# A change to a kernel

A Trainium2 kernel in raw Bass for eight cores. Each change is traced through the code before it is run; then its result is given, and at the end why.

## The inputs

From the reference program:

~~~python
kernel_name = 'mk_xattn_ffn_d1_seqx_r8_41d876'
~~~

The reference program's inputs, by name, type and shape, before any split over the cores:

~~~text
x: float32 [4, 256, 256]
ctx_1024: float32 [4, 256, 128]
L0_xattn_in_proj_w: float32 [256, 128]
L0_xattn_conv_w: float32 [256, 4]
L0_xattn_conv_b: float32 [256]
L0_xattn_x_proj_w: float32 [40, 256]
L0_xattn_dt_proj_w: float32 [256, 8]
L0_xattn_dt_proj_b: float32 [256]
L0_xattn_A_log: float32 [256, 16]
L0_xattn_D: float32 [256]
L0_ffn_wg: float32 [8, 256]
L0_ffn_gate_w: float32 [8, 256, 512]
L0_ffn_up_w: float32 [8, 256, 512]
L0_ffn_down_w: float32 [8, 512, 256]
L0_ffn_shared_gate_w: float32 [256, 512]
L0_ffn_shared_up_w: float32 [256, 512]
L0_ffn_shared_down_w: float32 [512, 256]
~~~

## The kernel

This version passes the check below. Parts that the changes do not touch are left out, as marked.

~~~python
from contextlib import ExitStack
import concourse.bass as bass
from concourse import mybir
F32 = mybir.dt.float32
F32R = mybir.dt.float32r
BF16 = mybir.dt.bfloat16
ALU = mybir.AluOpType
ACT = mybir.ActivationFunctionType
AX_X = mybir.AxisListType.X
P = 128
CORES = 8
B = 4
L = 256
OWN = 128
WIN = 2 * OWN
DM = 128
H = 256
KH = H // P
NS = 16
DR = 8
DC = 4
I = 512
IC = I // P
E = 8
EPS = 1e-5
BC = 2 * NS
SHARED = E
NG = 4
GROUPS = NS // NG
UNITS = [(k, g) for k in range(KH) for g in range(GROUPS)]
BLOCKS = WIN // P
KINDS = 3
GATE, UP, DOWN = range(KINDS)
TAP_ORDER = [(0, 1), (0, 2), (1, 1), (0, 3), (1, 2), (1, 3)]
MAT = KH * I
EXPERTS = [SHARED] + list(range(E))
STEPS = len(EXPERTS)
RAW = 8
SPLIT = 8
PLAIN_DOWNS = (1, 3, 5, 7)
RING = 3
FIRST_MATS = 3
assert IC * H == MAT and WIN == L and BLOCKS == 2
def use_order():
    order = []
    for i in range(STEPS + 2):
        if i < STEPS:
            order += [(i, GATE), (i, UP)]
        if i >= 2:
            order.append((i - 2, DOWN))
    return order
ORDER = use_order()
MATS = len(ORDER)
PLACE = {m: n for n, m in enumerate(ORDER)}
WHOLE = [PLACE[0, GATE], PLACE[0, UP]]
PLAIN = {PLACE[i, DOWN]: n for n, i in enumerate(PLAIN_DOWNS)}
SPLITS = [n for n in range(MATS) if n not in WHOLE and n not in PLAIN]
TURN = {n: j for j, n in enumerate(SPLITS)}
def highs_by(i):
    return min(len(SPLITS), SPLIT + sum(n <= PLACE[i, UP] + (i >= 2) for n in SPLITS))
def lows_of_hid(i):
    return sum(d not in PLAIN_DOWNS for d in range(i + 1))
HI_IN_UNIT = [1, 0, 1, 0, 0, 0, 1, 0]
C_CTX = 0
C_INW = C_CTX + DC - 1 + WIN
C_TAPS = C_INW + H
C_CONVB = C_TAPS + KH * DC
C_FIRST = C_CONVB + KH
C_XPW = C_FIRST
C_IDENT = C_XPW + KH * BC
C_LIVE = C_IDENT + P
C_ALOG = C_LIVE + 1
C_D = C_ALOG + KH * NS
C_RANK = C_D + KH
C_WG = C_RANK + E
C_END = C_WG + KH * E
T_DT, T_X, T_BIAS, T_END = range(0, 4 * H, H)
def build(nc, xz, xo, params, dt_w, weights, c_wire, out):
    with ExitStack() as stack:
        def sb(name, shape, dt=F32):
            return stack.enter_context(nc.sbuf_tensor(name, shape, dt))
        def sem(name):
            return stack.enter_context(nc.semaphore(name))
        par = sb("par", [P, C_END])
        dtw = sb("dtw", [DR, T_END])
        xz_sb = sb("xz_sb", [P, KH, H])
        xo_sb = sb("xo_sb", [P, H])
# ... lines 88 to 95 left out
        xp_w = par[:, C_XPW:C_IDENT].rearrange("p (k c) -> p k c", k=KH)
        ident = par[:, C_IDENT:C_LIVE]
        live = par[:, C_LIVE:C_ALOG]
        a_log = par[:, C_ALOG:C_D]
# ... lines 100 to 102 left out
        filler = sb("filler", [P, I], BF16)
        eps = sb("eps", [P, 1])
        ones_row = sb("ones_row", [1, P])
        live_half = sb("live_half", [P, 1])
        a_neg = sb("a_neg", [P, KH * NS])
        d_half = sb("d_half", [P, KH])
        diag_d = sb("diag_d", [P, KH, P])
        conv = sb("conv", [P, KH, WIN])
        tanh_u = sb("tanh_u", [P, KH, WIN])
        u2 = sb("u2", [P, KH, WIN])
        step_map = sb("step_map", [P, KH, H])
        c_rows = sb("c_rows", [NS, OWN])
        c_all = sb("c_all", [P, NS, OWN])
        b_t = sb("b_t", [P, BLOCKS, NS])
# ... lines 117 to 126 left out
        stats = sb("stats", [P, 2 * KH, 6])
        mv = sb("mv", [P, KH + 1, 2])
        neg_half_v = sb("neg_half_v", [P, KH + 1])
        lnv = sb("lnv", [P, KH + 1])
        rstd = sb("rstd", [P, KH + 1])
        nr = sb("nr", [P, KH + 1])
        root = sb("root", [P, KH + 1])
        half_root = sb("half_root", [P, KH])
        shift = sb("shift", [P, KH])
        whole_shift = sb("whole_shift", [P, KH])
        neg_mean = sb("neg_mean", [P, KH])
        z = sb("z", [P, KH, OWN])
        gate2 = sb("gate2", [P, KH, OWN])
        gate_t = sb("gate_t", [P, H])
        tanh_z = sb("tanh_z", [P, KH, OWN])
        xo_sum = sb("xo_sum", [P, 1])
        y_sum = sb("y_sum", [P, KH])
        sum0 = sb("sum0", [P, 1])
        mean = sb("mean", [P, 1])
        half_scale = sb("half_scale", [P, 1])
        x1 = sb("x1", [P, H])
        xc = sb("xc", [P, H])
        xc_t = sb("xc_t", [P, KH, P])
        xc_hi = sb("xc_hi", [P, KH, P], F32R)
        xc_lo = sb("xc_lo", [P, KH, P], F32R)
# ... lines 152 to 154 left out
        both = sb("both", [P, E])
        wts = sb("wts", [P, E + 1])
        def flat(buf, i):
            return buf[:, :, :].rearrange("p n t -> p (n t)")[:, i * I:(i + 1) * I]
# ... lines 159 to 165 left out
        ps_drive = [stack.enter_context(nc.psum_tensor(f"drives{i}", [P, 2 * I], F32)) for i in range(2)]
        bank = [ps_drive[i // 2][:, i % 2 * I:(i % 2 + 1) * I] for i in range(4)]
        bank += [stack.enter_context(nc.psum_tensor(f"bank{i}", [P, I], F32))[:, :] for i in range(4, 8)]
        ps_conv = bank[0:2]
        ps_xdbl = bank[0]
        ps_map = bank[2].rearrange("p (k c) -> p k c", k=KH)
        ps_ut = [bank[at][:, from_col:from_col + BLOCKS * P].rearrange("p (b c) -> p b c", b=BLOCKS)
                 for at, from_col in ((1, 0), (5, H))]
        ps_gt = bank[5][:, H:]
        ps_filler = bank[3]
        ps_step = [bank[at][:, 0:BLOCKS * P].rearrange("p (b c) -> p b c", b=BLOCKS) for at in (4, 7)]
        ps_c = bank[4]
        ps_y = [bank[5], bank[6]]
        ps_bt = bank[6][:, H:H + BLOCKS * NS]
        ps_delta = bank[6:8]
        ps_xct = bank[2:4]
        ps_logits = bank[3][:, 0:E]
# ... lines 183 to 190 left out
        par_in, par2_in, dtw_in = sem("par_in"), sem("par2_in"), sem("dtw_in")
# ... lines 192 to 196 left out
        whole_in = [sem(f"whole_in{m}") for m in (GATE, UP)]
        out_stored = sem("out_stored")
        filler_set, eps_set, ones_set, zeros_set = sem("filler_set"), sem("eps_set"), sem("ones_set"), sem("zeros_set")
        live_done, map_made, map_done = sem("live_done"), sem("map_made"), sem("map_done")
        a_exp_done, a_neg_done = sem("a_exp_done"), sem("a_neg_done")
        d_half_done, diag_d_done = sem("d_half_done"), sem("diag_d_done")
        xin_done, tap0_done = sem("xin_done"), sem("tap0_done")
        taps_done = [sem(f"taps_done{k}") for k in range(KH)]
        tanh_u_done, u_done = sem("tanh_u_done"), sem("u_done")
        xdbl_done, bt_done, ut_done = sem("xdbl_done"), sem("bt_done"), sem("ut_done")
        c_rows_done, c_copied = sem("c_rows_done"), sem("c_copied")
        b_t_done, half_diag_done, diag_b_done = sem("b_t_done"), sem("half_diag_done"), sem("diag_b_done")
        dtp_done, abs_done, exp_done, step_w_done, ln_done = sem("dtp_done"), sem("abs_done"), sem("exp_done"), sem("step_w_done"), sem("ln_done")
        q_done, t_done, delta_done, du_done, turned_done = sem("q_done"), sem("t_done"), sem("delta_done"), sem("du_done"), sem("turned_done")
# ... lines 211 to 213 left out
        zstats_link, zmv_done, zn_link, z_done = sem("zstats_link"), sem("zmv_done"), sem("zn_link"), sem("z_done")
        vneg_done, shift_done, tanh_z_done, gate2_done = sem("vneg_done"), sem("shift_done"), sem("tanh_z_done"), sem("gate2_done")
        root_done, lnv_done, rstd_done = sem("root_done"), sem("lnv_done"), sem("rstd_done")
        gt_done, gate_t_done = sem("gt_done"), sem("gate_t_done")
        xo_sum_done, gated_y_done, sum0_done, mean_done = sem("xo_sum_done"), sem("gated_y_done"), sem("sum0_done"), sem("mean_done")
        xc_done, xc_stats_done, mv_done, var_done = sem("xc_done"), sem("xc_stats_done"), sem("mv_done"), sem("var_done")
        xct_done, xc_hi_done, xc_lo_done, xc_t_done, x1_done = sem("xct_done"), sem("xc_hi_done"), sem("xc_lo_done"), sem("xc_t_done"), sem("x1_done")
        post_link, half_scale_done = sem("post_link"), sem("half_scale_done")
        logits_done, shifted_done, prob_done = sem("logits_done"), sem("shifted_done"), sem("prob_done")
# ... lines 223 to 230 left out
        def _(sp):
            sp.dma_start(par[:, 0:C_FIRST], params[:, 0:C_FIRST]).then_inc(par_in, 16)
            sp.dma_start(dtw[:, :], dt_w).then_inc(dtw_in, 16)
            sp.dma_start(par[:, C_FIRST:], params[:, C_FIRST:]).then_inc(par2_in, 16)
            sp.dma_start(xo_sb[:, :], xo).then_inc(xo_in, 16)
            sp.dma_start(xz_sb[:, :, :], xz.rearrange("(k p) h -> p k h", p=P)).then_inc(xz_in, 16)
            for n, (i, m) in enumerate(ORDER):
                if n == FIRST_MATS:
                    sp.wait_ge(c_rows_done, 1)
                    sp.dma_start(c_wire, c_rows[:, :]).then_inc(c_sent, 16)
                    sp.wait_ge(c_sent, 16)
# ... lines 242 to 259 left out
        def _(pe):
            def keep_warm(count, bank_of=ps_filler, cols=I):
                for _ in range(count):
                    nc.tensor.matmul(bank_of[:, 0:cols], filler[:, 0:P], filler[:, 0:cols], start=True, stop=True)
            pe.wait_ge(filler_set, 1)
            keep_warm(8)
            pe.wait_ge(par_in, 16)
            for k in range(KH):
                nc.tensor.matmul(ps_conv[k][:, 0:DC - 1 + WIN], in_w[:, k * P:(k + 1) * P], ctx,
# ... lines 269 to 276 left out
                for b in range(BLOCKS):
                    nc.tensor.matmul(ps_step[k][:, b, :], ones_row[:, :], dtw[0:1, T_BIAS + k * P:T_BIAS + (k + 1) * P],
                                     start=(b == 0), stop=False, skip_group_check=True)
            for k, j in TAP_ORDER:
                pe.wait_ge(taps_done[k], j)
                keep_warm(2, cols=3 * P)
            def turn_u(k):
                for b in range(BLOCKS):
                    mm = nc.tensor.transpose(ps_ut[k][:, b, :], u2[:, k, b * P:(b + 1) * P], ident)
                mm.then_inc(ut_done, 1)
            def add_step(k, half):
                for b in range(BLOCKS):
                    mm = nc.tensor.matmul(ps_step[k][:, b, :], u2[:, half, b * P:(b + 1) * P], step_map[:, half, k * P:(k + 1) * P],
                                          start=False, stop=(half == KH - 1), skip_group_check=True)
                return mm
            pe.wait_ge(map_done, 1)
            pe.wait_ge(u_done, 1)
            add_step(0, 0)
            add_step(1, 0)
            pe.wait_ge(u_done, KH)
            add_step(0, 1).then_inc(dtp_done, 1)
            pe.wait_ge(par2_in, 16)
            for b in range(BLOCKS):
                for k in range(KH):
                    mm = nc.tensor.matmul(ps_bt[:, b * NS:(b + 1) * NS], u2[:, k, b * P:(b + 1) * P], xp_w[:, k, NS:],
                                          start=(b == 0 and k == 0), stop=(k == KH - 1), skip_group_check=True)
            mm.then_inc(bt_done, 1)
            add_step(1, 1).then_inc(dtp_done, 1)
            for k in range(KH):
                mm = nc.tensor.matmul(ps_xdbl[0:NS, 0:OWN], xp_w[:, k, 0:NS], u2[:, k, OWN:], start=(k == 0), stop=(k == KH - 1))
            mm.then_inc(xdbl_done, 1)
            turn_u(0)
            turn_u(1)
            keep_warm(2)
            for step in (exp_done, q_done, t_done):
                pe.wait_ge(step, 1)
                keep_warm(2)
            def turn_delta(k):
                pe.wait_ge(delta_done, k + 1)
                pe.wait_ge(b_t_done, 1)
                for b in range(BLOCKS):
                    mm = nc.tensor.transpose(ps_delta[k][:, b * P:(b + 1) * P], delta_t[:, k, b, :], ident)
                mm.then_inc(turned_done, 1)
# ... lines 320 to 335 left out
            def skip(k):
                nc.tensor.matmul(ps_y[k][:, 0:P], u2[:, k, OWN:], diag_d[:, k, :], start=True, stop=False,
                                 skip_group_check=True)
            def add_states(u):
                k, g = UNITS[u]
                pe.wait_ge(*((part_done, u + 1) if u < len(UNITS) - 1 else (last_part_done, 1)))
                for n in range(NG):
                    mm = nc.tensor.matmul(ps_y[k][:, 0:P], part[u % 2][:, n, :], ident, start=False,
                                          stop=(g == GROUPS - 1 and n == NG - 1), is_transpose=True, skip_group_check=True)
                mm.then_inc(y_done, 1)
# ... lines 346 to 370 left out
            pe.wait_ge(scan_done, len(UNITS))
            keep_warm(3)
            add_states(len(UNITS) - 1)
            keep_warm(1)
            pe.wait_ge(gated_y_done, KH)
            keep_warm(2)
            for k in range(KH):
                pe.wait_ge(xc_done, k + 1)
                nc.tensor.transpose(ps_xct[k][:, 0:P], xc[:, k * P:(k + 1) * P], ident).then_inc(xct_done, 1)
            def logits():
                pe.wait_ge(xc_t_done, KH)
                for k in range(KH):
                    mm = nc.tensor.matmul(ps_logits, xc_t[:, k, :], wg[:, k, :], start=(k == 0), stop=(k == KH - 1))
                mm.then_inc(logits_done, 1)
            def project_whole(m):
                pe.wait_ge(whole_in[m], 16)
                for k in range(KH):
                    pe.wait_ge(xc_t_done, k + 1)
                    mm = nc.tensor.matmul((ps_gate if m == GATE else ps_up)[0], xc_t[:, k, :], w_whole[m][:, k * I:(k + 1) * I],
                                          start=(k == 0), stop=(k == KH - 1))
                mm.then_inc(mat_used, 1)
            def project(i, m):
# ... lines 393 to 396 left out
                if i >= 2:
                    pe.wait_ge(*((gated_done, i - 1) if m == GATE else (hid_done, i - 1)))
                elif m == UP:
                    pe.wait_ge(x1_done, 1)
                todo = [(x, w, k) for x, w in [(xc_hi, w_hi), (xc_lo, w_hi), (xc_hi, w_lo)] for k in range(KH)]
                for t, (x, w, k) in enumerate(todo):
                    if i == 1 and m == GATE and w is w_hi:
# ... lines 404 to 420 left out
            def down_plain(i):
                pe.wait_ge(down_in[PLAIN_DOWNS.index(i)], 16)
                pe.wait_ge(hid_hi_done, i + 1)
                for c in range(IC):
                    mm = nc.tensor.matmul(ps_out, hid_hi[i % 2][:, c, :].bitcast(F32),
                                          w_down[PLAIN_DOWNS.index(i)][:, c * H:(c + 1) * H],
                                          start=False, stop=False, skip_group_check=True)
                mm.then_inc(mat_used, 1)
# ... lines 429 to 462 left out
        def _(act):
            def split_hi(j):
                act.wait_ge(w_in[j % RAW], 16 * (j // RAW + 1))
                if j >= SPLIT:
                    act.wait_ge(mat_used, SPLITS[j - SPLIT] + 1)
                nc.scalar.copy(w_hi[j % SPLIT][:, :], w_raw[j % RAW][:, :]).then_inc(w_hi_done, 1)
            def variance_log(at):
                nc.scalar.activation(lnv[:, at], mv[:, at, 1], ACT.Ln, bias=eps[:, :]).then_inc(lnv_done, 1)
            def inverse_root(at, count):
                act.wait_ge(lnv_done, count)
                nc.scalar.activation(rstd[:, at], lnv[:, at], ACT.Exp, scale=-0.5).then_inc(rstd_done, 1)
            def tables(name):
                act.preload_act_table_set(name)
# ... lines 476 to 479 left out
                nc.scalar.activation(conv[:, k, :], ps_conv[k][:, 0:WIN], ACT.Identity, bias=conv_b[:, k:k + 1],
                                     scale=taps[:, k, 0:1]).then_inc(tap0_done, 1)
            act.wait_ge(map_made, 1)
            nc.scalar.mul(step_map[:, :, :], ps_map, 0.5).then_inc(map_done, 1)
            for k in range(KH):
                act.wait_ge(taps_done[k], DC - 1)
                nc.scalar.activation(tanh_u[:, k, :], conv[:, k, :], ACT.Tanh, scale=0.5).then_inc(tanh_u_done, 1)
                if k == 0:
                    act.wait_ge(xo_in, 16)
                    nc.scalar.activation(result[:, :], xo_sb[:, :], ACT.Identity, accum_out=xo_sum[:, :]).then_inc(xo_sum_done, 1)
            tables("natural_log_exp_and_others")
            act.wait_ge(par2_in, 16)
            nc.scalar.activation(a_neg[:, :], a_log, ACT.Exp).then_inc(a_exp_done, 1)
            def step_size(k):
                act.wait_ge(dtp_done, k + 1)
                nc.scalar.activation(step_abs[:, k, :, :], ps_step[k], ACT.Abs).then_inc(abs_done, 1)
            def step_exp(k):
                act.wait_ge(abs_done, k + 1)
                nc.scalar.activation(step_e[:, k, :, :], step_abs[:, k, :, :], ACT.Exp, scale=-1.0).then_inc(exp_done, 1)
            def step_1e(k):
                act.wait_ge(exp_done, k + 1)
                nc.scalar.activation(step_w[:, k, :, :], step_e[:, k, :, :], ACT.Identity, bias=1.0).then_inc(step_w_done, 1)
            def step_log(k):
                act.wait_ge(exp_done, k + 1)
                nc.scalar.activation(step_ln[:, k, :, :], step_e[:, k, :, :], ACT.Ln, bias=1.0).then_inc(ln_done, 1)
# ... lines 505 to 525 left out
            for u, (k, g) in enumerate(UNITS):
# ... lines 527 to 533 left out
                    act.wait_ge(zmv_done, 1)
                    variance_log(slice(0, KH))
                    inverse_root(slice(0, KH), 1)
                if u == 2:
                    tables("exp_and_others")
                if u == GROUPS:
                    act.wait_ge(shift_done, 2)
                    act.wait_ge(xz_in, 16)
                    for half in range(KH):
                        nc.scalar.activation(tanh_z[:, half, :], xz_sb[:, half, 0:OWN], ACT.Tanh, bias=shift[:, half:half + 1],
                                             scale=half_root[:, half:half + 1]).then_inc(tanh_z_done, 1)
                    for half in range(KH):
                        nc.scalar.activation(z[:, half, :], xz_sb[:, half, 0:OWN], ACT.Identity, bias=whole_shift[:, half:half + 1],
                                             scale=root[:, half:half + 1]).then_inc(z_done, 1)
                if u == len(UNITS) - 2:
                    act.wait_ge(gt_done, 1)
                    nc.scalar.mul(gate_t[:, :], ps_gt, 0.5).then_inc(gate_t_done, 1)
            act.wait_ge(c_in[GROUPS - 1], 16)
            nc.scalar.copy(ps_c, c_all[:, NS - NG:, :].rearrange("p n t -> p (n t)")).then_inc(c_copied, 1)
            tables("natural_log_exp_and_others")
            while split < SPLIT:
                split_hi(split)
                split += 1
            for k in range(KH):
# ... lines 558 to 588 left out
        def _(pool):
# ... lines 590 to 592 left out
                ins = nc.gpsimd.memset(decay[i][:, :, 0:1], 0.0)
            ins.then_inc(zeros_set, 1)
            pool.wait_ge(par2_in, 16)
            nc.gpsimd.tensor_scalar(live_half[:, :], live, 0.5, None, ALU.mult).then_inc(live_done, 1)
            nc.gpsimd.tensor_scalar(d_half[:, :], d_skip, 0.5, None, ALU.mult).then_inc(d_half_done, 1)
            pool.wait_ge(d_half_done, 1)
            nc.gpsimd.tensor_tensor(diag_d[:, :, :], ident.unsqueeze(1).to_broadcast([P, KH, P]),
# ... lines 600 to 602 left out
            def z_root():
# ... lines 604 to 611 left out
                pool.wait_ge(zn_link, 3)
                nc.gpsimd.tensor_tensor(r, c, y, ALU.mult).then_inc(root_done, 1)
                pool.wait_ge(root_done, 1)
                nc.gpsimd.tensor_scalar(half_root[:, :], r, 0.5, None, ALU.mult).then_inc(zn_link, 1)
                pool.wait_ge(zn_link, 4)
                nc.gpsimd.tensor_tensor(shift[:, :], neg_mean[:, :], half_root[:, :], ALU.mult).then_inc(shift_done, 1)
                nc.gpsimd.tensor_tensor(whole_shift[:, :], neg_mean[:, :], r, ALU.mult).then_inc(shift_done, 1)
            def b_diagonals(first, some):
                for b in range(BLOCKS):
                    ins = nc.gpsimd.tensor_tensor(diag_b[:, b, first:first + some, :],
                                                  ident.unsqueeze(1).to_broadcast([P, some, P]),
                                                  b_t[:, b, first:first + some].unsqueeze(2).to_broadcast([P, some, P]), ALU.mult)
                return ins
            def split_lo(j, cols=MAT, at=0):
                nc_cols = slice(at, at + cols)
                pool.wait_ge(w_hi_done, j + 1)
                return nc.gpsimd.tensor_tensor(w_lo[j % SPLIT][:, nc_cols], w_raw[j % RAW][:, nc_cols],
                                               w_hi[j % SPLIT][:, nc_cols].bitcast(F32), ALU.subtract)
            def parts(u):
                k, g = UNITS[u]
                pool.wait_ge(c_in[g], 16)
                pool.wait_ge(scan_done, u + 1)
                if u >= 2:
                    pool.wait_ge(y_done, u - 1)
                nc.gpsimd.tensor_tensor(part[u % 2][:, :, :], state[u % RING][:, :, OWN:],
                                        c_all[:, g * NG:(g + 1) * NG, :], ALU.mult).then_inc(part_done, 1)
            def gate_of_z():
                pool.wait_ge(z_done, KH)
                pool.wait_ge(tanh_z_done, KH)
                nc.gpsimd.tensor_tensor(gate2[:, :, :], tanh_z[:, :, :], z[:, :, :], ALU.mult).then_inc(gate2_done, 1)
            pool.wait_ge(b_t_done, 1)
            b_diagonals(0, NG // 2).then_inc(half_diag_done, 1)
# ... lines 644 to 660 left out
        def _(dve):
            links = {}
            def link(ins, chain):
                links[chain.name] = links.get(chain.name, 0) + 1
                ins.then_inc(chain, 1)
                dve.wait_ge(chain, links[chain.name])
# ... lines 667 to 680 left out
            for k in range(KH):
                ins = nc.vector.bn_stats(stats[:, k, :], xz_sb[:, k, :])
            ins.then_inc(zstats_link, 1)
            dve.wait_ge(bt_done, 1)
            dve.wait_ge(live_done, 1)
            nc.vector.tensor_scalar(b_t[:, 0, :], ps_bt[:, 0:NS], live_half[:, :], None, ALU.mult)
            nc.vector.tensor_scalar(b_t[:, 1, :], ps_bt[:, NS:], 0.5, None, ALU.mult).then_inc(b_t_done, 1)
            def step_sum(k):
                dve.wait_ge(exp_done, k + 1)
                nc.vector.scalar_tensor_tensor(out=ps_step[k], in0=ps_step[k], scalar=0.0,
                                               in1=step_e[:, k, :, :], op0=ALU.max, op1=ALU.add).then_inc(q_done, 1)
            def step_rest(k):
                dve.wait_ge(step_w_done, k + 1)
                dve.wait_ge(q_done, k + 1)
                nc.vector.scalar_tensor_tensor(out=ps_step[k], in0=step_w[:, k, :, :], scalar=-1.0,
                                               in1=ps_step[k], op0=ALU.add, op1=ALU.subtract).then_inc(t_done, 1)
            def step_total(k):
                dve.wait_ge(ln_done, k + 1)
                dve.wait_ge(t_done, k + 1)
                nc.vector.tensor_tensor(delta_t[:, k, :, :], step_ln[:, k, :, :], ps_step[k],
                                        ALU.subtract).then_inc(delta_done, 1)
            def step_u(k):
                dve.wait_ge(ut_done, k + 1)
                dve.wait_ge(delta_done, k + 1)
                nc.vector.scalar_tensor_tensor(out=du_t[:, k, :, :], in0=ps_ut[k], scalar=0.5,
                                               in1=delta_t[:, k, :, :], op0=ALU.mult, op1=ALU.mult).then_inc(du_done, 1)
# ... lines 707 to 714 left out
            def last_parts():
                u = len(UNITS) - 1
                dve.wait_ge(c_copied, 1)
                dve.wait_ge(scan_done, u + 1)
                dve.wait_ge(y_done, u - 1)
                nc.vector.tensor_tensor(part[u % 2][:, :, :], state[u % RING][:, :, OWN:],
                                        ps_c.rearrange("p (n t) -> p n t", n=NG), ALU.mult).then_inc(last_part_done, 1)
            def gated_y(k):
                at = slice(k * P, (k + 1) * P)
                dve.wait_ge(y_done, (k + 1) * GROUPS)
                nc.vector.scalar_tensor_tensor(out=ps_y[k][:, 0:P], in0=ps_y[k][:, 0:P], scalar=1.0, in1=gate_t[:, at],
                                               op0=ALU.mult, op1=ALU.mult, accum_out=y_sum[:, k:k + 1]).then_inc(gated_y_done, 1)
            def first_scan(half):
                some = slice(half * NG // 2, (half + 1) * NG // 2)
                dve.wait_ge(*((drive_done, 1) if half else (half_drive_done, 1)))
                dve.wait_ge(*((decay_done, 1) if half else (half_decay_done, 1)))
                ins = nc.vector.tensor_tensor_scan(state[0][:, some, :].rearrange("p n t -> p (n t)"),
                                                   decay[0][:, some, :].rearrange("p n t -> p (n t)"),
                                                   ps_drive[1][:, half * I:(half + 1) * I], 0.0, ALU.mult, ALU.add)
                if half:
                    ins.then_inc(scan_done, 1)
            step_sum(0)
            dve.wait_ge(xdbl_done, 1)
            nc.vector.tensor_scalar(c_rows[:, :], ps_xdbl[0:NS, 0:OWN], 0.5, None, ALU.mult).then_inc(c_rows_done, 1)
            step_rest(0)
            step_total(0)
            step_u(0)
# ... lines 742 to 744 left out
            for k in range(KH):
                ins = nc.vector.bn_aggr(mv[:, k, :], stats[:, k, :])
            ins.then_inc(zmv_done, 1)
            dve.wait_ge(zeros_set, 1)
            first_scan(0)
            dve.wait_ge(zmv_done, 1)
            nc.vector.tensor_scalar(neg_mean[:, :], mv[:, 0:KH, 0], -1.0, None, ALU.mult)
            nc.vector.tensor_scalar(neg_half_v[:, 0:KH], mv[:, 0:KH, 1], EPS, -0.5, ALU.add, ALU.mult).then_inc(vneg_done, 1)
            step_total(1)
            step_u(1)
            first_scan(1)
# ... lines 756 to 761 left out
                    dve.wait_ge(xo_sum_done, 1)
                    nc.vector.tensor_scalar(sum0[:, :], y_sum[:, 0:1], xo_sum[:, :], None, ALU.add).then_inc(sum0_done, 1)
            last_parts()
            gated_y(1)
            dve.wait_ge(gated_y_done, KH)
            dve.wait_ge(sum0_done, 1)
            nc.vector.tensor_scalar(mean[:, :], y_sum[:, 1:2], sum0[:, :], 1.0 / H, ALU.add, ALU.mult).then_inc(mean_done, 1)
            dve.wait_ge(mean_done, 1)
            for k in range(KH):
                at = slice(k * P, (k + 1) * P)
                nc.vector.scalar_tensor_tensor(out=xc[:, at], in0=ps_y[k][:, 0:P], scalar=mean[:, :], in1=xo_sb[:, at],
                                               op0=ALU.subtract, op1=ALU.add).then_inc(xc_done, 1)
            for k in range(KH):
                dve.wait_ge(xc_done, k + 1)
                nc.vector.bn_stats(stats[:, KH + k, :], xc[:, k * P:(k + 1) * P]).then_inc(xc_stats_done, 1)
            dve.wait_ge(xc_stats_done, KH)
            nc.vector.bn_aggr(mv[:, KH, :], stats[:, KH:, :]).then_inc(mv_done, 1)
            dve.wait_ge(mv_done, 1)
            nc.vector.tensor_scalar(neg_half_v[:, KH:KH + 1], mv[:, KH, 1:2], EPS, -0.5, ALU.add, ALU.mult).then_inc(var_done, 1)
            for k in range(KH):
                at = slice(k * P, (k + 1) * P)
                ins = nc.vector.tensor_tensor(x1[:, at], ps_y[k][:, 0:P], xo_sb[:, at], ALU.add)
            ins.then_inc(x1_done, 1)
            y, v, c = rstd[:, KH:], neg_half_v[:, KH:], nr[:, KH:]
            dve.wait_ge(var_done, 1)
            dve.wait_ge(rstd_done, 2)
# ... lines 788 to 796 left out
            def route(ins):
                link(ins, route_link)
# ... lines 799 to 846 left out
                    nc.vector.tensor_tensor(hid_lo[(i - 1) % 2][:, :, :],
                                            ps_hid[(i - 1) % 2].rearrange("p (c t) -> p c t", c=IC),
                                            hid_hi[(i - 1) % 2][:, :, :].bitcast(F32), ALU.subtract).then_inc(hid_lo_done, 1)
            dve.wait_ge(x1_done, 1)
            dve.wait_ge(mat_used, MATS)
            nc.vector.tensor_tensor(result[:, :], ps_out, x1[:, :], ALU.add).then_inc(result_done, 1)
def kernel(x, ctx_1024, L0_xattn_in_proj_w, L0_xattn_conv_w, L0_xattn_conv_b, L0_xattn_x_proj_w,
           L0_xattn_dt_proj_w, L0_xattn_dt_proj_b, L0_xattn_A_log, L0_xattn_D, L0_ffn_wg, L0_ffn_gate_w,
           L0_ffn_up_w, L0_ffn_down_w, L0_ffn_shared_gate_w, L0_ffn_shared_up_w, L0_ffn_shared_down_w):
    import numpy as np
    import concourse.bacc as bacc
    from concourse.bass_utils import run_bass_kernel_spmd
    def halves(a):
        a = np.asarray(a).reshape(-1, P, int(np.prod(np.shape(a)[1:], dtype=int)))
        return a.transpose(1, 0, 2).reshape(P, -1)
    xp = np.concatenate([np.asarray(L0_xattn_x_proj_w)[DR + NS:].T, np.asarray(L0_xattn_x_proj_w)[DR:DR + NS].T], axis=1)
    gate = np.concatenate([np.asarray(L0_ffn_gate_w), np.asarray(L0_ffn_shared_gate_w)[None]])
    up = np.concatenate([np.asarray(L0_ffn_up_w), np.asarray(L0_ffn_shared_up_w)[None]])
    down = np.concatenate([np.asarray(L0_ffn_down_w), np.asarray(L0_ffn_shared_down_w)[None]])
    weights = np.ascontiguousarray(
        np.stack([np.stack([halves(gate[e]), halves(up[e]), halves(down[e])]) for e in range(E + 1)]))
    dt_w = np.zeros((DR, T_END), np.float32)
    dt_w[:, T_DT:T_DT + H] = np.asarray(L0_xattn_dt_proj_w).T
    dt_w[:, T_X:T_X + H] = np.asarray(L0_xattn_x_proj_w)[:DR]
    dt_w[0, T_BIAS:T_BIAS + H] = np.asarray(L0_xattn_dt_proj_b)
    x, ctx_1024 = np.asarray(x), np.asarray(ctx_1024)
    in_maps = []
    for core in range(CORES):
        batch, half = divmod(core, 2)
        own = slice(half * OWN, (half + 1) * OWN)
        other = slice((1 - half) * OWN, (2 - half) * OWN)
        window = np.zeros((DM, DC - 1 + WIN), np.float32)
        seen = ctx_1024[batch, :(half + 1) * OWN].T
        window[:, DC - 1 + WIN - seen.shape[1]:] = seen
        params = np.concatenate([
            window, np.asarray(L0_xattn_in_proj_w).T, halves(L0_xattn_conv_w), halves(L0_xattn_conv_b),
            halves(xp), np.eye(P, dtype=np.float32), np.full((P, 1), half, np.float32),
            halves(L0_xattn_A_log), halves(L0_xattn_D),
            np.tile(np.arange(E, 0, -1, dtype=np.float32), (P, 1)), halves(np.asarray(L0_ffn_wg).T)], axis=1)
        in_maps.append({
            "xz": np.ascontiguousarray(np.concatenate([x[batch][:, own], x[batch][:, other]], axis=1)),
            "xo": np.ascontiguousarray(x[batch, own]),
            "params": np.ascontiguousarray(params),
            "dt_w": dt_w,
            "weights": weights,
        })
    nc = bacc.Bacc("TRN2", target_bir_lowering=False, num_devices=CORES)
    args = [nc.dram_tensor(name, a.shape, mybir.dt.from_np(a.dtype), kind="ExternalInput").ap()
            for name, a in in_maps[0].items()]
    args.append(nc.dram_tensor("c_wire", (NS, OWN), F32, kind="Internal").ap())
    args.append(nc.dram_tensor("out", (OWN, H), F32, kind="ExternalOutput").ap())
    build(nc, *args)
    result = run_bass_kernel_spmd(nc, in_maps, core_ids=list(range(CORES)))
    return np.concatenate([result.results[core]["out"] for core in range(CORES)]).reshape(B, L, H)
~~~

## The check

Each version is built for the chip and then run in the instruction-level simulator with its race detector on. The run must end, and the outputs must be finite and agree with the reference within bounds. A version can fail by a data race, a semaphore race, a deadlock, NaN or inf, wrong values, a read of memory that it has not written, or a refusal by the build. The simulator fills memory that was never written with NaN and refuses most reads of bytes that still belong to an earlier tile. The race detector takes semaphore waits and drains, with what follows from them, as order. Queue order serves between TensorE's matmuls and transposes, except in the row-tile case below; on another engine it does not order a compute instruction's write after an earlier compute instruction's read, whatever the distance. It also counts as data races, when nothing orders them, two engines on one PSUM bank and 32-partition quadrant, reads included; two matmuls from different row tiles of one tiling mode into one bank and quadrant; and two Pool instructions in which different Q7 cores both read or both write the same 16 partitions, the cores being counted from each operand's start partition. A wait on an engine's compute instruction covers its earlier compute instructions. Most reads of SBUF or PSUM bytes last written under another tensor's name are refused, padding included.

## Change 1, to the kernel above

~~~diff
--- before.py
+++ after.py
@@ -53,14 +53,17 @@
 MATS = len(ORDER)
 PLACE = {m: n for n, m in enumerate(ORDER)}
 WHOLE = [PLACE[0, GATE], PLACE[0, UP]]
+SENT_LATE = 3
 PLAIN = {PLACE[i, DOWN]: n for n, i in enumerate(PLAIN_DOWNS)}
 SPLITS = [n for n in range(MATS) if n not in WHOLE and n not in PLAIN]
 TURN = {n: j for j, n in enumerate(SPLITS)}
+FETCH = sorted(range(MATS), key=lambda n: n + (SENT_LATE - 0.5 if n in PLAIN else 0))
 def highs_by(i):
     return min(len(SPLITS), SPLIT + sum(n <= PLACE[i, UP] + (i >= 2) for n in SPLITS))
 def lows_of_hid(i):
     return sum(d not in PLAIN_DOWNS for d in range(i + 1))
-HI_IN_UNIT = [1, 0, 1, 0, 0, 0, 1, 0]
+HI_IN_UNIT = [0, 0, 0, 1, 0, 0, 1, 0]
+HI_FIRST = 5
 C_CTX = 0
 C_INW = C_CTX + DC - 1 + WIN
 C_TAPS = C_INW + H
@@ -103,14 +106,13 @@
         filler = sb("filler", [P, I], BF16)
         eps = sb("eps", [P, 1])
         ones_row = sb("ones_row", [1, P])
-        live_half = sb("live_half", [P, 1])
         a_neg = sb("a_neg", [P, KH * NS])
         d_half = sb("d_half", [P, KH])
         diag_d = sb("diag_d", [P, KH, P])
         conv = sb("conv", [P, KH, WIN])
         tanh_u = sb("tanh_u", [P, KH, WIN])
         u2 = sb("u2", [P, KH, WIN])
-        step_map = sb("step_map", [P, KH, H])
+        step_map = sb("step_map", [P, KH, KH, P + NS])
         c_rows = sb("c_rows", [NS, OWN])
         c_all = sb("c_all", [P, NS, OWN])
         b_t = sb("b_t", [P, BLOCKS, NS])
@@ -131,9 +133,7 @@
         rstd = sb("rstd", [P, KH + 1])
         nr = sb("nr", [P, KH + 1])
         root = sb("root", [P, KH + 1])
-        half_root = sb("half_root", [P, KH])
         shift = sb("shift", [P, KH])
-        whole_shift = sb("whole_shift", [P, KH])
         neg_mean = sb("neg_mean", [P, KH])
         z = sb("z", [P, KH, OWN])
         gate2 = sb("gate2", [P, KH, OWN])
@@ -142,10 +142,9 @@
         xo_sum = sb("xo_sum", [P, 1])
         y_sum = sb("y_sum", [P, KH])
         sum0 = sb("sum0", [P, 1])
-        mean = sb("mean", [P, 1])
+        mean_down = sb("mean_down", [P, 1])
         half_scale = sb("half_scale", [P, 1])
         x1 = sb("x1", [P, H])
-        xc = sb("xc", [P, H])
         xc_t = sb("xc_t", [P, KH, P])
         xc_hi = sb("xc_hi", [P, KH, P], F32R)
         xc_lo = sb("xc_lo", [P, KH, P], F32R)
@@ -173,10 +172,11 @@
                  for at, from_col in ((1, 0), (5, H))]
         ps_gt = bank[5][:, H:]
         ps_filler = bank[3]
-        ps_step = [bank[at][:, 0:BLOCKS * P].rearrange("p (b c) -> p b c", b=BLOCKS) for at in (4, 7)]
+        ps_step_b = bank[4][:, 0:BLOCKS * (P + NS)].rearrange("p (b c) -> p b c", b=BLOCKS)
+        ps_bt = ps_step_b[:, :, P:]
+        ps_step = [ps_step_b[:, :, 0:P], bank[7][:, 0:BLOCKS * P].rearrange("p (b c) -> p b c", b=BLOCKS)]
         ps_c = bank[4]
         ps_y = [bank[5], bank[6]]
-        ps_bt = bank[6][:, H:H + BLOCKS * NS]
         ps_delta = bank[6:8]
         ps_xct = bank[2:4]
         ps_logits = bank[3][:, 0:E]
@@ -197,13 +197,13 @@
         whole_in = [sem(f"whole_in{m}") for m in (GATE, UP)]
         out_stored = sem("out_stored")
         filler_set, eps_set, ones_set, zeros_set = sem("filler_set"), sem("eps_set"), sem("ones_set"), sem("zeros_set")
-        live_done, map_made, map_done = sem("live_done"), sem("map_made"), sem("map_done")
+        b_cols_done, map_made, map_done = sem("b_cols_done"), sem("map_made"), sem("map_done")
         a_exp_done, a_neg_done = sem("a_exp_done"), sem("a_neg_done")
         d_half_done, diag_d_done = sem("d_half_done"), sem("diag_d_done")
         xin_done, tap0_done = sem("xin_done"), sem("tap0_done")
         taps_done = [sem(f"taps_done{k}") for k in range(KH)]
         tanh_u_done, u_done = sem("tanh_u_done"), sem("u_done")
-        xdbl_done, bt_done, ut_done = sem("xdbl_done"), sem("bt_done"), sem("ut_done")
+        xdbl_done, ut_done = sem("xdbl_done"), sem("ut_done")
         c_rows_done, c_copied = sem("c_rows_done"), sem("c_copied")
         b_t_done, half_diag_done, diag_b_done = sem("b_t_done"), sem("half_diag_done"), sem("diag_b_done")
         dtp_done, abs_done, exp_done, step_w_done, ln_done = sem("dtp_done"), sem("abs_done"), sem("exp_done"), sem("step_w_done"), sem("ln_done")
@@ -216,7 +216,7 @@
         root_done, lnv_done, rstd_done = sem("root_done"), sem("lnv_done"), sem("rstd_done")
         gt_done, gate_t_done = sem("gt_done"), sem("gate_t_done")
         xo_sum_done, gated_y_done, sum0_done, mean_done = sem("xo_sum_done"), sem("gated_y_done"), sem("sum0_done"), sem("mean_done")
-        xc_done, xc_stats_done, mv_done, var_done = sem("xc_done"), sem("xc_stats_done"), sem("mv_done"), sem("var_done")
+        x1_stats_done, mv_done, var_done = sem("x1_stats_done"), sem("mv_done"), sem("var_done")
         xct_done, xc_hi_done, xc_lo_done, xc_t_done, x1_done = sem("xct_done"), sem("xc_hi_done"), sem("xc_lo_done"), sem("xc_t_done"), sem("x1_done")
         post_link, half_scale_done = sem("post_link"), sem("half_scale_done")
         logits_done, shifted_done, prob_done = sem("logits_done"), sem("shifted_done"), sem("prob_done")
@@ -234,8 +234,9 @@
             sp.dma_start(par[:, C_FIRST:], params[:, C_FIRST:]).then_inc(par2_in, 16)
             sp.dma_start(xo_sb[:, :], xo).then_inc(xo_in, 16)
             sp.dma_start(xz_sb[:, :, :], xz.rearrange("(k p) h -> p k h", p=P)).then_inc(xz_in, 16)
-            for n, (i, m) in enumerate(ORDER):
-                if n == FIRST_MATS:
+            for at, n in enumerate(FETCH):
+                i, m = ORDER[n]
+                if at == FIRST_MATS:
                     sp.wait_ge(c_rows_done, 1)
                     sp.dma_start(c_wire, c_rows[:, :]).then_inc(c_sent, 16)
                     sp.wait_ge(c_sent, 16)
@@ -262,7 +263,7 @@
                 for _ in range(count):
                     nc.tensor.matmul(bank_of[:, 0:cols], filler[:, 0:P], filler[:, 0:cols], start=True, stop=True)
             pe.wait_ge(filler_set, 1)
-            keep_warm(8)
+            keep_warm(10)
             pe.wait_ge(par_in, 16)
             for k in range(KH):
                 nc.tensor.matmul(ps_conv[k][:, 0:DC - 1 + WIN], in_w[:, k * P:(k + 1) * P], ctx,
@@ -277,40 +278,33 @@
                 for b in range(BLOCKS):
                     nc.tensor.matmul(ps_step[k][:, b, :], ones_row[:, :], dtw[0:1, T_BIAS + k * P:T_BIAS + (k + 1) * P],
                                      start=(b == 0), stop=False, skip_group_check=True)
-            for k, j in TAP_ORDER:
-                pe.wait_ge(taps_done[k], j)
-                keep_warm(2, cols=3 * P)
+            for k in range(KH):
+                pe.wait_ge(taps_done[k], DC - 1)
+                keep_warm(2 - k, cols=3 * P)
             def turn_u(k):
                 for b in range(BLOCKS):
                     mm = nc.tensor.transpose(ps_ut[k][:, b, :], u2[:, k, b * P:(b + 1) * P], ident)
                 mm.then_inc(ut_done, 1)
             def add_step(k, half):
+                cols = P + NS if k == 0 else P
                 for b in range(BLOCKS):
-                    mm = nc.tensor.matmul(ps_step[k][:, b, :], u2[:, half, b * P:(b + 1) * P], step_map[:, half, k * P:(k + 1) * P],
-                                          start=False, stop=(half == KH - 1), skip_group_check=True)
+                    mm = nc.tensor.matmul((ps_step[1] if k else ps_step_b)[:, b, :], u2[:, half, b * P:(b + 1) * P],
+                                          step_map[:, half, k, 0:cols], start=False, stop=(half == KH - 1), skip_group_check=True)
                 return mm
             pe.wait_ge(map_done, 1)
+            pe.wait_ge(b_cols_done, 1)
             pe.wait_ge(u_done, 1)
             add_step(0, 0)
-            add_step(1, 0)
             pe.wait_ge(u_done, KH)
             add_step(0, 1).then_inc(dtp_done, 1)
             pe.wait_ge(par2_in, 16)
-            for b in range(BLOCKS):
-                for k in range(KH):
-                    mm = nc.tensor.matmul(ps_bt[:, b * NS:(b + 1) * NS], u2[:, k, b * P:(b + 1) * P], xp_w[:, k, NS:],
-                                          start=(b == 0 and k == 0), stop=(k == KH - 1), skip_group_check=True)
-            mm.then_inc(bt_done, 1)
-            add_step(1, 1).then_inc(dtp_done, 1)
             for k in range(KH):
                 mm = nc.tensor.matmul(ps_xdbl[0:NS, 0:OWN], xp_w[:, k, 0:NS], u2[:, k, OWN:], start=(k == 0), stop=(k == KH - 1))
             mm.then_inc(xdbl_done, 1)
+            add_step(1, 0)
+            add_step(1, 1).then_inc(dtp_done, 1)
             turn_u(0)
             turn_u(1)
-            keep_warm(2)
-            for step in (exp_done, q_done, t_done):
-                pe.wait_ge(step, 1)
-                keep_warm(2)
             def turn_delta(k):
                 pe.wait_ge(delta_done, k + 1)
                 pe.wait_ge(b_t_done, 1)
@@ -371,12 +365,21 @@
             pe.wait_ge(scan_done, len(UNITS))
             keep_warm(3)
             add_states(len(UNITS) - 1)
+            def turn_x1(k):
+                pe.wait_ge(x1_done, k + 1)
+                nc.tensor.matmul(ps_xct[k][:, 0:P], x1[:, k * P:(k + 1) * P], ident, start=True, stop=False, is_transpose=True,
+                                 skip_group_check=True)
+            def centre(k):
+                pe.wait_ge(mean_done, 1)
+                nc.tensor.matmul(ps_xct[k][:, 0:P], mean_down[:, :].to_broadcast([P, P]), ident, start=False, stop=True,
+                                 skip_group_check=True).then_inc(xct_done, 1)
+            turn_x1(0)
             keep_warm(1)
             pe.wait_ge(gated_y_done, KH)
-            keep_warm(2)
-            for k in range(KH):
-                pe.wait_ge(xc_done, k + 1)
-                nc.tensor.transpose(ps_xct[k][:, 0:P], xc[:, k * P:(k + 1) * P], ident).then_inc(xct_done, 1)
+            keep_warm(1)
+            centre(0)
+            turn_x1(1)
+            centre(1)
             def logits():
                 pe.wait_ge(xc_t_done, KH)
                 for k in range(KH):
@@ -397,7 +400,7 @@
                 if i >= 2:
                     pe.wait_ge(*((gated_done, i - 1) if m == GATE else (hid_done, i - 1)))
                 elif m == UP:
-                    pe.wait_ge(x1_done, 1)
+                    pe.wait_ge(x1_done, KH)
                 todo = [(x, w, k) for x, w in [(xc_hi, w_hi), (xc_lo, w_hi), (xc_hi, w_lo)] for k in range(KH)]
                 for t, (x, w, k) in enumerate(todo):
                     if i == 1 and m == GATE and w is w_hi:
@@ -480,7 +483,9 @@
                 nc.scalar.activation(conv[:, k, :], ps_conv[k][:, 0:WIN], ACT.Identity, bias=conv_b[:, k:k + 1],
                                      scale=taps[:, k, 0:1]).then_inc(tap0_done, 1)
             act.wait_ge(map_made, 1)
-            nc.scalar.mul(step_map[:, :, :], ps_map, 0.5).then_inc(map_done, 1)
+            nc.scalar.mul(step_map[:, :, :, 0:P], ps_map.rearrange("p h (k c) -> p h k c", k=KH), 0.5).then_inc(map_done, 1)
+            act.wait_ge(par2_in, 16)
+            nc.scalar.activation(a_neg[:, :], a_log, ACT.Exp).then_inc(a_exp_done, 1)
             for k in range(KH):
                 act.wait_ge(taps_done[k], DC - 1)
                 nc.scalar.activation(tanh_u[:, k, :], conv[:, k, :], ACT.Tanh, scale=0.5).then_inc(tanh_u_done, 1)
@@ -488,8 +493,6 @@
                     act.wait_ge(xo_in, 16)
                     nc.scalar.activation(result[:, :], xo_sb[:, :], ACT.Identity, accum_out=xo_sum[:, :]).then_inc(xo_sum_done, 1)
             tables("natural_log_exp_and_others")
-            act.wait_ge(par2_in, 16)
-            nc.scalar.activation(a_neg[:, :], a_log, ACT.Exp).then_inc(a_exp_done, 1)
             def step_size(k):
                 act.wait_ge(dtp_done, k + 1)
                 nc.scalar.activation(step_abs[:, k, :, :], ps_step[k], ACT.Abs).then_inc(abs_done, 1)
@@ -534,24 +537,23 @@
                     act.wait_ge(zmv_done, 1)
                     variance_log(slice(0, KH))
                     inverse_root(slice(0, KH), 1)
-                if u == 2:
+                if u == GROUPS - 1:
                     tables("exp_and_others")
                 if u == GROUPS:
-                    act.wait_ge(shift_done, 2)
+                    act.wait_ge(shift_done, 1)
                     act.wait_ge(xz_in, 16)
                     for half in range(KH):
-                        nc.scalar.activation(tanh_z[:, half, :], xz_sb[:, half, 0:OWN], ACT.Tanh, bias=shift[:, half:half + 1],
-                                             scale=half_root[:, half:half + 1]).then_inc(tanh_z_done, 1)
-                    for half in range(KH):
-                        nc.scalar.activation(z[:, half, :], xz_sb[:, half, 0:OWN], ACT.Identity, bias=whole_shift[:, half:half + 1],
+                        nc.scalar.activation(z[:, half, :], xz_sb[:, half, 0:OWN], ACT.Identity, bias=shift[:, half:half + 1],
                                              scale=root[:, half:half + 1]).then_inc(z_done, 1)
+                    act.wait_ge(z_done, KH)
+                    nc.scalar.activation(tanh_z[:, :, :], z[:, :, :], ACT.Tanh, scale=0.5).then_inc(tanh_z_done, 1)
                 if u == len(UNITS) - 2:
                     act.wait_ge(gt_done, 1)
                     nc.scalar.mul(gate_t[:, :], ps_gt, 0.5).then_inc(gate_t_done, 1)
             act.wait_ge(c_in[GROUPS - 1], 16)
             nc.scalar.copy(ps_c, c_all[:, NS - NG:, :].rearrange("p n t -> p (n t)")).then_inc(c_copied, 1)
             tables("natural_log_exp_and_others")
-            while split < SPLIT:
+            while split < HI_FIRST:
                 split_hi(split)
                 split += 1
             for k in range(KH):
@@ -593,7 +595,7 @@
                 ins = nc.gpsimd.memset(decay[i][:, :, 0:1], 0.0)
             ins.then_inc(zeros_set, 1)
             pool.wait_ge(par2_in, 16)
-            nc.gpsimd.tensor_scalar(live_half[:, :], live, 0.5, None, ALU.mult).then_inc(live_done, 1)
+            nc.gpsimd.tensor_scalar(step_map[:, :, 0, P:], xp_w[:, :, NS:], 0.5, None, ALU.mult).then_inc(b_cols_done, 1)
             nc.gpsimd.tensor_scalar(d_half[:, :], d_skip, 0.5, None, ALU.mult).then_inc(d_half_done, 1)
             pool.wait_ge(d_half_done, 1)
             nc.gpsimd.tensor_tensor(diag_d[:, :, :], ident.unsqueeze(1).to_broadcast([P, KH, P]),
@@ -612,10 +614,7 @@
                 pool.wait_ge(zn_link, 3)
                 nc.gpsimd.tensor_tensor(r, c, y, ALU.mult).then_inc(root_done, 1)
                 pool.wait_ge(root_done, 1)
-                nc.gpsimd.tensor_scalar(half_root[:, :], r, 0.5, None, ALU.mult).then_inc(zn_link, 1)
-                pool.wait_ge(zn_link, 4)
-                nc.gpsimd.tensor_tensor(shift[:, :], neg_mean[:, :], half_root[:, :], ALU.mult).then_inc(shift_done, 1)
-                nc.gpsimd.tensor_tensor(whole_shift[:, :], neg_mean[:, :], r, ALU.mult).then_inc(shift_done, 1)
+                nc.gpsimd.tensor_tensor(shift[:, :], neg_mean[:, :], r, ALU.mult).then_inc(shift_done, 1)
             def b_diagonals(first, some):
                 for b in range(BLOCKS):
                     ins = nc.gpsimd.tensor_tensor(diag_b[:, b, first:first + some, :],
@@ -637,7 +636,7 @@
                                         c_all[:, g * NG:(g + 1) * NG, :], ALU.mult).then_inc(part_done, 1)
             def gate_of_z():
                 pool.wait_ge(z_done, KH)
-                pool.wait_ge(tanh_z_done, KH)
+                pool.wait_ge(tanh_z_done, 1)
                 nc.gpsimd.tensor_tensor(gate2[:, :, :], tanh_z[:, :, :], z[:, :, :], ALU.mult).then_inc(gate2_done, 1)
             pool.wait_ge(b_t_done, 1)
             b_diagonals(0, NG // 2).then_inc(half_diag_done, 1)
@@ -681,10 +680,11 @@
             for k in range(KH):
                 ins = nc.vector.bn_stats(stats[:, k, :], xz_sb[:, k, :])
             ins.then_inc(zstats_link, 1)
-            dve.wait_ge(bt_done, 1)
-            dve.wait_ge(live_done, 1)
-            nc.vector.tensor_scalar(b_t[:, 0, :], ps_bt[:, 0:NS], live_half[:, :], None, ALU.mult)
-            nc.vector.tensor_scalar(b_t[:, 1, :], ps_bt[:, NS:], 0.5, None, ALU.mult).then_inc(b_t_done, 1)
+            dve.wait_ge(abs_done, 1)
+            nc.vector.tensor_scalar(b_t[:, 0, :], ps_bt[:, 0, :], live, None, ALU.mult)
+            nc.vector.tensor_copy(b_t[:, 1, :], ps_bt[:, 1, :]).then_inc(b_t_done, 1)
+            dve.wait_ge(xdbl_done, 1)
+            nc.vector.tensor_scalar(c_rows[:, :], ps_xdbl[0:NS, 0:OWN], 0.5, None, ALU.mult).then_inc(c_rows_done, 1)
             def step_sum(k):
                 dve.wait_ge(exp_done, k + 1)
                 nc.vector.scalar_tensor_tensor(out=ps_step[k], in0=ps_step[k], scalar=0.0,
@@ -734,8 +734,6 @@
                 if half:
                     ins.then_inc(scan_done, 1)
             step_sum(0)
-            dve.wait_ge(xdbl_done, 1)
-            nc.vector.tensor_scalar(c_rows[:, :], ps_xdbl[0:NS, 0:OWN], 0.5, None, ALU.mult).then_inc(c_rows_done, 1)
             step_rest(0)
             step_total(0)
             step_u(0)
@@ -745,11 +743,13 @@
             for k in range(KH):
                 ins = nc.vector.bn_aggr(mv[:, k, :], stats[:, k, :])
             ins.then_inc(zmv_done, 1)
+            dve.wait_ge(zmv_done, 1)
+            for k in range(KH):
+                nc.vector.tensor_scalar(neg_mean[:, k:k + 1], mv[:, k, 0:1], -1.0, None, ALU.mult)
+                ins = nc.vector.tensor_scalar(neg_half_v[:, k:k + 1], mv[:, k, 1:2], EPS, -0.5, ALU.add, ALU.mult)
+            ins.then_inc(vneg_done, 1)
             dve.wait_ge(zeros_set, 1)
             first_scan(0)
-            dve.wait_ge(zmv_done, 1)
-            nc.vector.tensor_scalar(neg_mean[:, :], mv[:, 0:KH, 0], -1.0, None, ALU.mult)
-            nc.vector.tensor_scalar(neg_half_v[:, 0:KH], mv[:, 0:KH, 1], EPS, -0.5, ALU.add, ALU.mult).then_inc(vneg_done, 1)
             step_total(1)
             step_u(1)
             first_scan(1)
@@ -762,26 +762,25 @@
                     dve.wait_ge(xo_sum_done, 1)
                     nc.vector.tensor_scalar(sum0[:, :], y_sum[:, 0:1], xo_sum[:, :], None, ALU.add).then_inc(sum0_done, 1)
             last_parts()
+            def x1_half(k):
+                at = slice(k * P, (k + 1) * P)
+                dve.wait_ge(gated_y_done, k + 1)
+                nc.vector.tensor_tensor(x1[:, at], ps_y[k][:, 0:P], xo_sb[:, at], ALU.add).then_inc(x1_done, 1)
+            def x1_stats(k):
+                dve.wait_ge(x1_done, k + 1)
+                nc.vector.bn_stats(stats[:, KH + k, :], x1[:, k * P:(k + 1) * P]).then_inc(x1_stats_done, 1)
+            x1_half(0)
+            x1_stats(0)
             gated_y(1)
             dve.wait_ge(gated_y_done, KH)
             dve.wait_ge(sum0_done, 1)
-            nc.vector.tensor_scalar(mean[:, :], y_sum[:, 1:2], sum0[:, :], 1.0 / H, ALU.add, ALU.mult).then_inc(mean_done, 1)
-            dve.wait_ge(mean_done, 1)
-            for k in range(KH):
-                at = slice(k * P, (k + 1) * P)
-                nc.vector.scalar_tensor_tensor(out=xc[:, at], in0=ps_y[k][:, 0:P], scalar=mean[:, :], in1=xo_sb[:, at],
-                                               op0=ALU.subtract, op1=ALU.add).then_inc(xc_done, 1)
-            for k in range(KH):
-                dve.wait_ge(xc_done, k + 1)
-                nc.vector.bn_stats(stats[:, KH + k, :], xc[:, k * P:(k + 1) * P]).then_inc(xc_stats_done, 1)
-            dve.wait_ge(xc_stats_done, KH)
+            nc.vector.tensor_scalar(mean_down[:, :], y_sum[:, 1:2], sum0[:, :], -1.0 / H, ALU.add, ALU.mult).then_inc(mean_done, 1)
+            x1_half(1)
+            x1_stats(1)
+            dve.wait_ge(x1_stats_done, KH)
             nc.vector.bn_aggr(mv[:, KH, :], stats[:, KH:, :]).then_inc(mv_done, 1)
             dve.wait_ge(mv_done, 1)
             nc.vector.tensor_scalar(neg_half_v[:, KH:KH + 1], mv[:, KH, 1:2], EPS, -0.5, ALU.add, ALU.mult).then_inc(var_done, 1)
-            for k in range(KH):
-                at = slice(k * P, (k + 1) * P)
-                ins = nc.vector.tensor_tensor(x1[:, at], ps_y[k][:, 0:P], xo_sb[:, at], ALU.add)
-            ins.then_inc(x1_done, 1)
             y, v, c = rstd[:, KH:], neg_half_v[:, KH:], nr[:, KH:]
             dve.wait_ge(var_done, 1)
             dve.wait_ge(rstd_done, 2)
@@ -847,7 +846,7 @@
                     nc.vector.tensor_tensor(hid_lo[(i - 1) % 2][:, :, :],
                                             ps_hid[(i - 1) % 2].rearrange("p (c t) -> p c t", c=IC),
                                             hid_hi[(i - 1) % 2][:, :, :].bitcast(F32), ALU.subtract).then_inc(hid_lo_done, 1)
-            dve.wait_ge(x1_done, 1)
+            dve.wait_ge(x1_done, KH)
             dve.wait_ge(mat_used, MATS)
             nc.vector.tensor_tensor(result[:, :], ps_out, x1[:, :], ALU.add).then_inc(result_done, 1)
 def kernel(x, ctx_1024, L0_xattn_in_proj_w, L0_xattn_conv_w, L0_xattn_conv_b, L0_xattn_x_proj_w,
~~~

### Trace

1. The hunks, in order.
 - Constants: `FETCH` reorders loads; `HI_IN_UNIT` drops from three to two early splits; `HI_FIRST = 5`.
 - SBUF: `live_half`, `half_root`, `whole_shift`, `xc` go; `step_map` becomes [P, 2, 2, 144]; `mean` becomes `mean_down`.
 - PSUM: `ps_bt` moves from bank 6 into bank 4, beside `ps_step[0]`.
 - Semaphores: `live_done`, `bt_done`, `xc_done`, `xc_stats_done` go; `b_cols_done`, `x1_stats_done` come.
 - SP: loop over `FETCH`.
 - PE: filler counts, tap waits, `add_step` width and order, three waits gone, `turn_x1`/`centre` for the transposes, `x1_done` to KH.
 - ACT: `step_map` write, Exp moved up, z before tanh_z, table set and split counts.
 - Pool: B columns into `step_map`, `shift` alone, `tanh_z_done` to 1.
 - DVE: b_t source, c_rows earlier, the z statistics split, x1 and its statistics.

2. `FETCH`. ORDER has 27 entries: G at 3i-2, U at 3i-1 for i >= 2, D1 at 9, D3 at 15, D5 at 21, D7 at 25. The plain keys are 11.5, 17.5, 23.5, 27.5. The order is 0..8, 10, 11, 9, 12, 13, 14, 16, 17, 15, 18, 19, 20, 22, 23, 21, 24, 26, 25. The first three entries are still 0, 1, 2, so `at == FIRST_MATS` fires at the old place. Each entry occurs once and splits stay in order, so the `w_in[j % RAW]` counts hold.

3. Can a late plain load wait on its own user? D1 follows n=11, which is j=8, raw slot 0. That slot frees when split 0 has been consumed, and `split_hi(0)` has no `mat_used` wait. D5 (21) follows n=23, j=18, reusing j=10's slot; hi 10 waits `mat_used` >= SPLITS[2]+1 = 5. D7 (25) follows n=26, j=20, reusing j=12's slot, and hi 12 waits for 7. All are well before the plain matrix's use. The SP waits themselves are left out.

4. Split counts. ACT does one hi at u=3, one at u=6, then `while split < HI_FIRST` brings it to 5. Splits 0..4 are 1G, 1U, 2G, 2U, 0D. Splits 5, 6, 7 (3G, 3U, 4G) must come in the later left-out ACT lines; `highs_by(0)` is still 8. Pool's `split_lo` placement in its unit loop is left out as well, so whether a `w_hi_done` wait there precedes a `parts(u)` cannot be seen. No printed line closes a cycle.

5. `step_map` layout. ps_map is [P, 2, 256], and `rearrange("p h (k c) -> p h k c")` gives [P,2,2,128], the shape of `step_map[:, :, :, 0:P]`. Column k*128+c lands at [half, k, c], the old value. Pool writes `step_map[:, :, 0, P:]`, [P,2,16], from `xp_w[:, :, NS:]`, after `par2_in`. These are other bytes than ACT's. PE waits `map_done` and `b_cols_done` before reading. `add_step(1, ..)` uses cols = 128, so the unwritten [.., 1, 128:144] is never read.

6. Bank 4 accumulation bits. Bias b=0 writes columns 0:128 with start=True, clearing the whole bank in all four quadrants. Bias b=1 writes 144:272 with start=False. `add_step(0,0)` writes 0:144 and 144:288. Columns 0:128 and 144:272 have bits set and add; 128:144 and 272:288 are clear and are overwritten. `add_step(0,1)` then adds everywhere. That is the Trainium skill's PSUM rule, one `first_mm` then disjoint columns in a shared bank. Is there a second start in bank 4 in between? Fillers go to bank 3, so none is printed. The output is 144 columns, within a bank.

7. B values. u2 carries twice u; the old scale was 0.5·live and 0.5. Pool now folds 0.5 into the map, DVE multiplies block 0 by `live` and copies block 1. The values match. Who orders `live`? `abs_done` comes from ACT, which earlier executed `act.wait_ge(par2_in, 16)`, so DVE's wait covers the DMA.

8. Bank 4 readers. DVE reads `ps_bt` after `abs_done` 1, hence after ACT's Abs read of bank 4, and after `dtp_done` 1, hence after PE's last write. ACT's next steps for k=0 read SBUF; step_size(1) reads bank 7. PE goes on to banks 0, 7, 1, 5. No two engines share bank 4.

9. PE reordering and removed waits. ps_xdbl starts bank 0 after `u_done` KH, as before. `add_step(1,0)` now follows it into bank 7, where only the biases lie. The dropped `exp_done`, `q_done`, `t_done` waits: the next printed writes are banks 6 and 7 in `turn_delta`, behind `delta_done` k+1, and delta follows q and t through `step_total`. c_rows precedes delta on DVE, so that wait covers the bank 0 read too. Does `xdbl_done` block DVE in a cycle? PE reaches it with `u_done`, `map_done`, `b_cols_done`, `par2_in`, none of which needs b_t or c_rows.

10. Taps: PE waits 3 on each `taps_done[k]`, values the old order also reached; the fillers touch bank 3 only.

11. Exp moved up: a_log arrives with `par2_in`, waited just above. ACT is then in a set that must also serve Tanh; the ScalarE page lists both in `exp_and_others`. The first `tables` call is left out. The later preload at u=3 is still before the Tanh at u=4.

12. z. Pool computes `shift = neg_mean * r` after `root_done`; one increment, waited as 1. ACT's read of root follows through the same wait. z needs two increments, waited KH by ACT itself; tanh(0.5·z) equals the old expression. `tanh_z_done` gets one increment, and Pool waits 1. The removed `zn_link` increment and its wait 4 go together. On DVE `vneg_done` sits on the last of four writes, after `zmv_done` 1; neg_mean is covered.

13. x1. `x1_half(0)` waits `gated_y_done` 1; gated_y(0) ran in the loop, with `xo_sum_done` waited afterwards, which carries `xo_in`. It reads bank 5 while PE is on bank 6. `x1_half(1)` waits 2. `x1_stats` waits its own half. x1 variance equals xc variance, since they differ by a row constant. `mean_down` uses -1/H, giving minus the mean.

14. Transposes. `turn_x1(0)`: start=True into bank 2 after `scan_done` 8, so scans no longer read banks 2 and 3. Does the filler between destroy it? `keep_warm(1)` writes bank 3 only; centre(0) finds bank 2's bits intact. An fp32 transpose sets the bits by the Trainium skill's PSUM page (only 1- and 2-byte ones do not), so centre adds. centre: out[m,n] = sum_p mean_down[p]·ident[p,n] = mean_down[n], with n the token. That is xc transposed. The broadcast stationary operand has a zero element step inside each partition, written before `mean_done`. Bank 3 gets turn_x1(1) after the last filler.

15. Cycle check: DVE issues x1_half(0) before gated_y(1); PE issues add_states(7) before turn_x1(0), so y_done reaches 8 without needing x1. centre(0) needs mean, which precedes x1_half(1). `xct_done` still rises once per k, after the final sum. ACT reading bank 2 while `turn_x1(1)` and `centre(1)` run meets PE only in bank 3. Printed `x1_done` waits are k+1 or KH.

16. SBUF shrinks: step_map adds 256 bytes, xc alone frees 1024.

17. Weighing: no printed line leads to a failure. The riskiest new access is centre's accumulation onto the transposed x1 with a filler between; it is closed by the filler lying in bank 3 and turn_x1(1) following it. The shared bank 4 is closed by `dve.wait_ge(abs_done, 1)`. What remains is the unseen Pool and ACT split schedule, where a hang would be the failure. The forecast is a pass.

Verdict before the run: it passes the check (chance of passing: 85 in 100).

### Result

The version passed the check. It also gave the right result on a Trainium2 chip.

## Why change 1 passed

A near version failed with a data race:

~~~text
PsumBankConflict: PSUM bank conflict (core 0): Activation READ(bank4) and the earlier DVE READ(bank4) both use PSUM bank 4, partitions 0-31, and nothing orders them: the earlier instruction is DVE instruction #13 and engine Activation is only synchronized with DVE instructions through #9.
Prior Instruction I-971 : DVE TensorCopy out=[dt.float32@b_t_set+16:[[32, 128], [1, 16]]] in=[dt.float32@bank4_set+272:[[512, 128], [1, 16]]]  update:S[b_t_done]++1
Current Instruction I-640 : ACT Activation wait:S[dtp_done]>=1 out=[dt.float32@step_abs_set:[[512, 128], [1, 256]]] in=[dt.float32@bank4_set:[[512, 128], [144, 2], [1, 128]], 0, 1, 0] func=ActivationFunctionType.Abs  update:S[abs_done]++1
~~~

From that version to this one:

~~~diff
--- before.py
+++ after.py
@@ -681,5 +681,5 @@
                 ins = nc.vector.bn_stats(stats[:, k, :], xz_sb[:, k, :])
             ins.then_inc(zstats_link, 1)
-            dve.wait_ge(dtp_done, 1)
+            dve.wait_ge(abs_done, 1)
             nc.vector.tensor_scalar(b_t[:, 0, :], ps_bt[:, 0, :], live, None, ALU.mult)
             nc.vector.tensor_copy(b_t[:, 1, :], ps_bt[:, 1, :]).then_inc(b_t_done, 1)
~~~

The riskiest spot is PSUM bank 4. It now holds both the step columns, which ACT reads with `ACT.Abs`, and the B columns, which DVE reads into `b_t`. Both become ready with the same `add_step(0, 1).then_inc(dtp_done, 1)`. In this version DVE executes `dve.wait_ge(abs_done, 1)` first. That increment sits on ACT's Abs for k = 0, so ACT's bank 4 read is over before DVE's two reads start. ACT's next steps for k = 0 read SBUF, and k = 1 uses bank 7.

The near version waited `dtp_done` there instead. That orders DVE after PE, but ACT waits for the same count, so the two reads were siblings. The message names exactly that pair. DVE's TensorCopy reads `bank4_set+272` (columns 272:288, block 1 of B), and ACT's Abs waits `S[dtp_done]>=1`, synchronised with DVE only through #9.

The columns are disjoint and both accesses are reads. The deciding rule is that two engines may not be in one bank and 32-partition quadrant unordered, reads included. It is in the message and in the Trainium skill's PSUM page, which reports the collision as a hardware error with mostly wrong data for colliding readers. The near version on a chip: not run.

The accumulation in bank 4 holds because only bias block 0 has `start=True`.

The trace in hindsight. The forecast was right. Step 8 decided it: DVE reads `ps_bt` "after `abs_done` 1, hence after ACT's Abs read of bank 4". The near run confirms this is the line that matters. The fetch order, split indices, column ranges 0:144 and 144:288, and the 256 and 1024 bytes all recount.

The result settles the doubts kept open in steps 3, 4 and 11 (SP waits, ACT and Pool split schedule, first table preload), which rested on left-out lines. It also supports step 14: the mean adds onto the fp32 transpose, in the simulator and on the chip.

To carry over. When a change moves a matmul output into a bank that another engine reads, check that the two readers are ordered with each other. A shared wait on the producer's semaphore orders neither reader after the other, even for disjoint columns.
